# A change to a kernel

A Trainium2 kernel in raw Bass. Each change is traced through the code before it is run; then its result is given, and at the end why.

## The inputs

From the reference program:

~~~python
kernel_name = 'mk_lm_tower_d1_tok_ids1024_r4_4f51e9'
~~~

The reference program's inputs, by name, type and shape:

~~~text
x: int32 [8, 256]
L0_tok_level_emb: float32 [32, 256]
L0_attn_Wq: float32 [256, 256]
L0_attn_bq: float32 [256]
L0_attn_Wk: float32 [256, 256]
L0_attn_bk: float32 [256]
L0_attn_Wv: float32 [256, 256]
L0_attn_bv: float32 [256]
L0_attn_Wo: float32 [256, 256]
L0_attn_bo: float32 [256]
L0_attn_Er: float32 [512, 16]
L0_ffn_norm1_w: float32 [256]
L0_ffn_norm2_w: float32 [256]
L0_ffn_wq: float32 [256, 256]
L0_ffn_wk: float32 [256, 256]
L0_ffn_wv: float32 [256, 256]
L0_ffn_wo: float32 [256, 256]
L0_ffn_router_w: float32 [256, 8]
L0_ffn_sh_gate: float32 [256, 512]
L0_ffn_sh_up: float32 [256, 512]
L0_ffn_sh_down: float32 [512, 256]
L0_ffn_e_gate: float32 [8, 256, 512]
L0_ffn_e_up: float32 [8, 256, 512]
L0_ffn_e_down: float32 [8, 512, 256]
~~~

## The kernel

This version passes the check below. Parts that the changes do not touch are left out, as marked.

~~~python
import concourse.bass as bass
from concourse import mybir
from contextlib import ExitStack
F32 = mybir.dt.float32
F32R = mybir.dt.float32r
BF16 = mybir.dt.bfloat16
I32 = mybir.dt.int32
U32 = mybir.dt.uint32
ALU = mybir.AluOpType
ACT = mybir.ActivationFunctionType
AX = mybir.AxisListType
B, S, D = 8, 256, 256
T = B * S
H, DK = 16, 16
L = 32
E, F = 8, 512
P = 128
NT = T // P
DC = D // P
FC = F // P
QK_SCALE = 1.0 / DK ** 0.5
EMB_SCALE = 0.15
LN_EPS, RMS_EPS = 1e-5, 1e-6
LEFT = (0, 0, 1, 0, 2, 1)
RIGHT = (0, 1, 0, 2, 0, 1)
SLOTS = len(LEFT)
KP = SLOTS * DK
L3 = 3 * L
BP = 2
NPAIR = B // BP
QI = 16
# ... lines 32 to 37 stand in the diff
class Shared:
    pass
def names(n):
    return [str(i) for i in range(n)]
def first(i):
    return isinstance(i, int) and i == 0
class Chain:
    def __init__(self, eng, sem):
        self.eng, self.sem, self.base, self.k, self.trip, self.per = eng, sem, 0, 0, None, 0
    def enter(self, trip, per):
        self.base, self.k, self.trip, self.per = self.base + self.k, 0, trip, per
    def leave(self, trips):
        assert self.k == self.per, self.k
        self.base, self.k, self.trip = self.base + trips * self.per, 0, None
    def __call__(self, ins, apart=None):
        ins.then_inc(self.sem, 1)
        self.k += 1
        done = self.base + self.k
        self.eng.wait_ge(self.sem, done if self.trip is None else self.trip * self.per + done)
        if apart is not None:
            self.eng.sem_inc(apart)
def build_program(nc, a, outs):
    ctx = ExitStack()
    with ctx:
        def sem(name):
            return ctx.enter_context(nc.semaphore(name))
        def kept(name, shape, dt):
            return ctx.enter_context(nc.sbuf_tensor(name, shape, dt))
        g = Shared()
        g.sem = sem
        g.ps = ctx.enter_context(nc.psum_tensor("ps", [P, 8, 512], F32))
        g.identF = kept("identF", [P, P], F32)
        g.identB = kept("identB", [P, P], BF16)
# ... lines 71 to 77 stand in the diff
        g.XS = kept("XS", [P, NT, D], F32)
        g.pick = kept("pick", [P, 2, NT, E], F32)
        g.share = kept("share", [P, NT, 2], F32)
        g.LG = kept("LG", [P, NT, E], F32)
# ... lines 82 to 90 stand in the diff
                    return low.enter_context(nc.sbuf_tensor(name, shape, dt))
                g.WoT = lo("WoT", [P, DC, D], F32)
                g.R3 = lo("R3", [L3, D], BF16)
                g.OH3 = lo("OH3", [L3, (NPAIR + 1) * BP * S], BF16)
                g.ErT = lo("ErT", [KP, 2 * S], BF16)
                g.QT = lo("QT", [L, H, KP], BF16)
                g.ACP = lo("ACP", [L, H, L3], BF16)
# ... lines 98 to 104 left out
def split(eng, do, src, rest, rest2, out):
    do(eng.tensor_copy(out[0], src))
    do(eng.tensor_tensor(rest, src, out[0], ALU.subtract))
    do(eng.tensor_copy(out[1], rest))
    do(eng.tensor_tensor(rest2, rest, out[1], ALU.subtract))
    do(eng.tensor_copy(out[2], rest2))
def tables(nc, g, a):
    sem, ps = g.sem, g.ps
    s_in = [sem("in_" + n) for n in ("tok", "tab", "w", "er", "id", "wo", "bias")]
    s_dve, s_act, s_pool = sem("tab_dve"), sem("tab_act"), sem("tab_pool")
    s_lv, s_lvp, s_ln, s_xt, s_xtc, s_proj, s_sp, s_qkT, s_qkTc, s_ac, s_er, s_erT, s_idb, s_rs, s_zero = (
        sem("tab_" + n) for n in "levels levelsB norm xT xTc proj split qkT qkTc ac er erT idb rstd zero".split())
    with ExitStack() as c:
        def sb(n, sh, dt):
            return c.enter_context(nc.sbuf_tensor("t_" + n, sh, dt))
        tok, tokf = sb("tok", [B, S], I32), sb("tokf", [B, S], F32)
        acc, Dl, nD, rD, zer, lev = (sb(n, [B, S], F32) for n in ("acc", "Dl", "nD", "rD", "zer", "lev"))
        sel, lvl = sb("sel", [B, B, L3], F32), sb("lvl", [L3, 1], F32)
# ... lines 123 to 132 stand in the diff
        er, e1, e2 = sb("er", [P, 4, DK], F32), sb("e1", [P, 4, DK], F32), sb("e2", [P, 4, DK], F32)
# ... lines 134 to 140 stand in the diff
            @block.sync
            def _(sp):
                sp.dma_start(emb[:], a["emb"]).then_inc(s_in[1], 16)
                sp.dma_start(g.identF[:], a["ident"]).then_inc(s_in[4], 16)
                sp.dma_start(tok[:], a["x"]).then_inc(s_in[0], 16)
                sp.dma_start(sel[:], a["sel"]).then_inc(s_in[0], 16)
                sp.dma_start(lvl[:], a["lvl"]).then_inc(s_in[0], 16)
# ... lines 148 to 150 left out
                sp.dma_start(g.xs.rearrange("(n p r) d -> p n (r d)", r=3, p=P), zfill.unsqueeze(1).to_broadcast([P, SLOTS_X // 3, 3 * D])
# ... lines 152 to 154 left out
            def _(act):
                for n, w in enumerate((a["WqT"], a["WkT"], a["WvT"])):
                    act.dma_start(W[:, n], w).then_inc(s_in[2], 16)
                act.dma_start(bias[:], a["bias"]).then_inc(s_in[6], 16)
                act.dma_start(bo[:], a["bo"]).then_inc(s_in[6], 16)
                copy = lambda out, in_: nc.scalar.activation(out, in_, ACT.Copy)
                act.wait_ge(s_xt, 1)
                copy(xT[:], psf[:, 2048:2048 + DC * L].rearrange("p (c l) -> p c l", c=DC)).then_inc(s_xtc, 1)
                act.wait_ge(s_qkT, 1)
                for n in range(2):
                    copy(qkT[:, n].rearrange("p h l -> p (h l)"), ps[0:KP, 5 + n].bitcast(BF16)[:, 0:512]).then_inc(s_qkTc, 1)
                act.wait_ge(s_erT, 1)
                copy(g.ErT[:], ps[0:KP, 4].bitcast(BF16)[:, 0:512]).then_inc(s_act, 1)
# ... lines 168 to 188 left out
            def _(dve):
# ... lines 190 to 198 left out
                V.tensor_copy(g.identB[:], g.identF[:]).then_inc(s_idb, 1)
                V.tensor_scalar(g.negIB[:], g.identF[:], -1.0, None, ALU.mult).then_inc(s_idb, 1)
# ... lines 201 to 221 left out
                for n in range(SLOTS):
                    at = slice(n * DK, (n + 1) * DK)
# ... lines 224 to 236 left out
            def _(pe):
                mm = nc.tensor.matmul
# ... lines 239 to 268 left out
def level_attention(nc, g):
    sem, ps = g.sem, g.ps
    (s_evac, s_mx, s_tr, s_m, s_qp, s_qb, s_ap, s_ab, s_vp, s_vs, s_pv, s_ot, s_ms, s_apart) = (
        sem("la_" + n) for n in ("evac halfmax turned max q_made q_kept a_made a_kept "
                                 "v_made v_kept pv out init apart").split())
    s_built, s_ready, s_exp = ([sem("la_" + n + k) for k in names(2)] for n in ("built", "ready", "exp"))
    NS = 2 * STEPS
    UN = H // 2
    FIRST = ((6, 7), (2, 3))
    with ExitStack() as c:
        def sb(n, sh, dt):
            return c.enter_context(nc.sbuf_tensor("la_" + n, sh, dt))
        def flat(x, pattern):
            return x[:].rearrange(pattern)
        QB = flat(g.V2, "p t h d -> p (t h d)").bitcast(BF16)[0:KP].rearrange("p (f b h i) -> p f b h i", f=2, b=BP, h=H)
        AQ = flat(g.XS, "p t d -> p (t d)").bitcast(BF16)[0:L3].rearrange("p (f b h i) -> p f b h i", f=2, b=BP, h=H)
        rows = flat(g.HS, "p t d -> p (t d)")
        VW = BP * 2 * H * PADV
# ... lines 287 to 293 stand in the diff
            @block.gpsimd
            def _(pool):
                nc.gpsimd.memset(Vs[:, :, :, :, DK:PADV], 0.0).then_inc(s_ms, 1)
                pool.wait_ge(s_ms, 1)
                nc.gpsimd.memset(Vs[:, :, :, :, DK:DK + 1], 1.0).then_inc(s_ms, 1)
            @block.tensor
            def _(pe):
                mm = nc.tensor.matmul
                def make_unit(pair, half, u, made, banks=(6, 7), kept=None):
# ... lines 303 to 305 left out
                    rhs = OHq[:, bass.ds(pair, 1), :, half, :]
                    for k in range(2):
                        last = mm(ps[0:KP, banks[0], k * BP * P:(k + 1) * BP * P], g.QT[:, 2 * u + k], rhs, start=True, stop=True)
# ... lines 309 to 314 left out
                def build(pair, n, jh):
                    half, k = divmod(n % NS, STEPS)
                    q0 = k * QI
                    if n >= 2:
                        pe.wait_ge(s_exp[jh], pair * NS + n - 1)
                    bank = ps[:, 2 * (n % 2) + jh]
# ... lines 321 to 325 left out
                    for i in range(QI):
                        w0 = S - (half * P + q0 + i) + jh * P
                        last = mm(cols[:, :, i], g.ErT[:, w0:w0 + P], q[:, :, q0 + i], start=False, stop=False,
                                  skip_group_check=True)
                    last.then_inc(s_built[jh], 1)
# ... lines 331 to 335 left out
                def subtract_max(pair, n):
                    pe.wait_ge(s_m, pair * NS + n + 1)
                    for jh in range(2):
# ... lines 339 to 341 left out
                        last.then_inc(s_ready[jh], 1)
                def make_values(pair, b):
                    pe.wait_ge(s_vs, pair * BP + b + 1)
                    pe.wait_ge(s_ot, pair * 4 + 1)
# ... lines 346 to 349 left out
                def weigh_values(pair, half, b, groups):
                    if groups[0] == 0:
                        for jh in range(2):
                            pe.wait_ge(s_exp[jh], pair * NS + (half + 1) * STEPS)
                        pe.wait_ge(s_vs, pair * BP + BP + 1)
                        pe.wait_ge(s_ot, pair * 4 + half * 2 + b + 1)
# ... lines 356 to 361 left out
                    if groups[-1] == NG - 1:
                        last.then_inc(s_pv, 1)
# ... lines 364 to 393 left out
            def _(act):
                def keep_unit(half, u, made, bank=7):
                    act.wait_ge(s_ap, made)
                    nc.scalar.activation(AQ[:, half, :, 2 * u:2 * u + 2], ps[0:L3, bank].rearrange("p (h b i) -> p b h i", h=2, b=BP),
                                         ACT.Copy).then_inc(s_ab, 1)
                def copy_half(pair, n):
                    act.wait_ge(s_built[0], pair * NS + n + 1)
                    nc.scalar.activation(SA[:, n % 2], ps[:, 2 * (n % 2)], ACT.Copy).then_inc(s_evac, 1)
                nc.scalar.activation(AQ[0:1, 0, 0, 0, 0:1], g.identF[0:1, 0:1], ACT.Copy).then_inc(s_ab, 1)
                nc.scalar.activation(Vs[0:1, 0, 0, 0, 0:1], g.identF[0:1, 0:1], ACT.Copy).then_inc(s_vs, 1)
                act.wait_ge(s_vs, 1)
# ... lines 405 to 408 left out
                with act.Fori(0, NPAIR) as pair:
                    for n in range(NS):
# ... lines 411 to 414 left out
                        if n < BP:
                            act.wait_ge(s_vp, pair * BP + n + 1)
                            nc.scalar.activation(Vs[:, n, :, :, 0:DK], ps[:, 5].rearrange("p (j h d) -> p j h d", j=2, h=H),
                                                 ACT.Copy).then_inc(s_vs, 1)
                        for jh in range(2):
                            act.wait_ge(s_ready[jh], pair * NS + n + 1)
                            nc.scalar.activation(PT[:, half, jh, :, k * QI:(k + 1) * QI],
                                                 ps[:, 2 * (n % 2) + jh].rearrange("p (h i) -> p h i", i=QI),
                                                 ACT.Exp, scale=QK_SCALE).then_inc(s_exp[jh], 1)
# ... lines 424 to 426 left out
            def _(dve):
# ... lines 428 to 431 left out
                def keep_out(pair, half, b):
                    dve.wait_ge(s_pv, pair * 4 + half * 2 + b + 1)
                    nc.vector.tensor_copy(g.OT[:, bass.ds(pair * 4 + b * 2 + half, 1)], ps[:, 5].rearrange("p (o g i) -> p o g i", o=1, g=NG)
                                          ).then_inc(s_ot, 1)
                nc.vector.memset(QB[0:1, 0, 0, 0, 0:1], 0.0).then_inc(s_qb, 1)
                nc.vector.memset(g.OT[0:1, 0, 0, 0:1], 0.0).then_inc(s_ot, 1)
                dve.wait_ge(s_qb, 1)
                dve.wait_ge(s_ot, 1)
# ... lines 440 to 446 left out
                with dve.Fori(0, NPAIR) as pair:
                    for n in range(NS):
                        half, k = divmod(n, STEPS)
                        dve.wait_ge(s_tr, pair * NS + n + 1)
                        nc.vector.reduce_max(m[:, n % 2], XT.rearrange("p (q j) -> p q j", q=4), AX.X).then_inc(s_m, 1)
# ... lines 452 to 460 left out
GT = 2
GN = NT // GT
GC = GT * P
def pe_turn_rows(nc, pe, g, s, i):
    pe.wait_ge(s.ots, i + 1)
    if not first(i):
        pe.wait_ge(s.at, i)
    for k in range(GT):
        for grp in range(NG):
            last = nc.tensor.transpose(g.ps[:, k, grp * P:(grp + 1) * P], s.OTs[:, k, grp], g.identF[:])
    last.then_inc(s.rows, 1)
def pe_turn_att(nc, pe, g, s, i):
    pe.wait_ge(s.at, i + 1)
# ... lines 474 to 479 left out
def act_keep_att(nc, act, g, s, i, s_h):
# ... lines 481 to 483 left out
    nc.scalar.activation(s.ATT[:], g.ps[:, 2].rearrange("p (c t) -> p c t", c=DC), ACT.Copy).then_inc(s.attc, 1)
def dve_fetch_sums(nc, dve, g, s, i):
    nc.vector.tensor_copy(s.OTs[:], g.OT[:, bass.ds(i * GT, GT)]).then_inc(s.ots, 1)
def dve_divide_heads(nc, dve, g, s, i):
    dve.wait_ge(s.rows, i + 1)
    if not first(i):
        dve.wait_ge(s.at, i)
    rows = g.ps[:, 0:GT].rearrange("p k (h d) -> p (k h) d", d=PADV)
    nc.vector.reciprocal(s.rec[:], rows[:, :, DK]).then_inc(s.recip, 1)
# ... lines 493 to 495 left out
    nc.vector.tensor_tensor(s.AT[:].rearrange("p k (h d) -> p (k h) d", d=DK), rows[:, :, 0:DK],
                            s.rec[:].unsqueeze(2).to_broadcast([P, GT * H, DK]), ALU.mult).then_inc(s.at, 1)
def head_buffers(g, c, nc, tag):
    def sb(n, sh):
        return c.enter_context(nc.sbuf_tensor(tag + n, sh, F32))
    s = Shared()
    s.OTs, s.AT, s.ATT, s.rec = sb("OTs", [P, GT, NG, P]), sb("AT", [P, GT, D]), sb("ATT", [P, DC, GC]), sb("rec", [P, GT * H])
    s.ots, s.rows, s.recip, s.at, s.att, s.attc = (g.sem(tag + n) for n in ("ots", "rows", "recip", "at", "att", "attc"))
    return s
def project(nc, g, a):
    sem, ps = g.sem, g.ps
    (s_h, s_hs, s_var, s_rs, s_x, s_ms, s_r2, s_hn, s_ht, s_htc, s_moved, s_v, s_vk, s_dv, s_half, s_apart) = (
        sem("pj_" + n) for n in "h hs var rs x ms r2 hn ht htc moved v vkept dve half apart".split())
    s_q, s_hi, s_r1, s_mi, s_lo = ([sem("pj_" + n + k) for k in "qk"] for n in ("made_", "high_", "rest_", "mid_", "low_"))
    with ExitStack() as c:
        def sb(n, sh, dt):
            return c.enter_context(nc.sbuf_tensor("pj_" + n, sh, dt))
        s = head_buffers(g, c, nc, "pj_")
        st, mv, half = sb("st", [P, GT, 6], F32), sb("mv", [P, GT, 8], F32), sb("half", [P, GT], F32)
        hn, hT = sb("hn", [P, GT, D], F32), sb("hT", [P, DC, GC], F32)
        w1 = sb("w1", [P, D], F32)
# ... lines 517 to 523 stand in the diff
                sp.dma_start(w1[:], a["w1"]).then_inc(s_moved, 16)
                for n, w in enumerate((a["wq"], a["wk"], a["wv"])):
                    sp.dma_start(W[:, n], w).then_inc(s_moved, 16)
# ... lines 527 to 539 stand in the diff
            def _(pool):
                nc.gpsimd.memset(half[:], -0.5).then_inc(s_half, 1)
                pool.wait_ge(s_half, 1)
                def powers(t):
                    pool.wait_ge(s_var, t + 1)
                    nc.gpsimd.tensor_tensor(mv[:, :, 3], mv[:, :, 2], half[:], ALU.pow).then_inc(s_rs, 1)
                    pool.wait_ge(s_ms, t + 1)
                    nc.gpsimd.tensor_tensor(mv[:, :, 5], mv[:, :, 4], half[:], ALU.pow).then_inc(s_r2, 1)
                def low(i, n):
                    pool.wait_ge(s_mi[n], i + 1)
                    nc.gpsimd.tensor_tensor(parts[:, n, 2], r1[:, n], parts[:, n, 1], ALU.subtract).then_inc(s_lo[n], 1)
                powers(0)
                with pool.Fori(0, GN - 1) as t:
# ... lines 553 to 555 left out
                for n in range(2):
                    low(GN - 1, n)
            @block.tensor
            def _(pe):
                mm = nc.tensor.matmul
# ... lines 561 to 594 left out
                pe.wait_ge(s_moved, 64)
# ... lines 596 to 613 left out
            def _(act):
                def copy(out, in_):
                    return nc.scalar.activation(out, in_, ACT.Copy)
                def residual(i):
                    act.wait_ge(s_h, i + 1)
                    copy(g.HS[:, bass.ds(i * GT, GT)], ps[:, 3].rearrange("p (k d) -> p k d", d=D)).then_inc(s_hs, 1)
                def turned(i):
                    act.wait_ge(s_ht, i + 1)
                    copy(hT[:], ps[:, 4].rearrange("p (c t) -> p c t", c=DC)).then_inc(s_htc, 1)
                def high(i, n):
                    act.wait_ge(s_q[n], i + 1)
                    act.wait_ge(s_moved, i * 32 + 64)
                    copy(parts[:, n, 0], ps[:, 5 + n]).then_inc(s_hi[n], 1)
                def mid(i, n):
                    act.wait_ge(s_r1[n], i + 2)
                    copy(parts[:, n, 1], r1[:, n]).then_inc(s_mi[n], 1)
                def value(i):
                    act.wait_ge(s_v, i + 1)
                    copy(g.V2[:, bass.ds(i * GT, GT)], ps[:, 7].rearrange("p (k h d) -> p k h d", h=H, d=DK)).then_inc(s_vk, 1)
# ... lines 633 to 657 left out
            def _(dve):
                V = nc.vector
                do = Chain(dve, s_dv)
                def rest(i, n):
                    dve.wait_ge(s_hi[n], i + 1)
                    V.tensor_tensor(r1[:, n], ps[:, 5 + n], parts[:, n, 0], ALU.subtract).then_inc(s_r1[n], 1)
# ... lines 664 to 685 left out
                for n in range(2):
                    V.memset(parts[0:1, n, 0, 0:1], 0.0).then_inc(s_r1[n], 1)
# ... lines 688 to 694 left out
                dve.wait_ge(s_moved, 64)
# ... lines 696 to 705 left out
                    rest(t, 1)
                with dve.Fori(0, GN - 3) as t:
                    do.enter(t, 2 + 2 * GT)
                    trip(t, True, True)
                do.leave(GN - 3)
                trip(GN - 3, True, False)
# ... lines 712 to 844 stand in the diff
        sem("rt_" + n) for n in "in h x2 var r2 hn ht htc h2 logits lkept dve half kept apart".split())
    with ExitStack() as c:
        def sb(n, sh, dt):
            return c.enter_context(nc.sbuf_tensor("rt_" + n, sh, dt))
        s = head_buffers(g, c, nc, "rt_")
        st, mv, half = sb("st", [P, GT, 6], F32), sb("mv", [P, GT, 6], F32), sb("half", [P, GT], F32)
        X2, hn, hT = sb("X2", [P, GT, D], F32), sb("hn", [P, GT, D], F32), sb("hT", [P, DC, GC], F32)
        w2, W, rw = sb("w2", [P, D], F32), sb("W", [P, DC, D], F32), sb("rw", [P, DC, E], F32)
        with nc.Block() as block:
            @block.sync
            def _(sp):
                for o, i in ((W, a["wo"]), (w2, a["w2"]), (rw, a["rw"])):
# ... lines 857 to 861 left out
            def _(pool):
                nc.gpsimd.memset(half[:], -0.5).then_inc(s_half, 1)
                pool.wait_ge(s_half, 1)
                with pool.Fori(0, GN) as t:
# ... lines 866 to 868 left out
                    nc.gpsimd.tensor_copy(g.XS[:, bass.ds(t * GT, GT)], hn[:]).then_inc(s_kept, 1)
            @block.tensor
            def _(pe):
                mm = nc.tensor.matmul
# ... lines 873 to 886 left out
                def logits(i):
# ... lines 888 to 892 left out
                    last.then_inc(s_lg, 1)
# ... lines 894 to 913 left out
            def _(act):
                def turned(i):
                    act.wait_ge(s_ht, i + 1)
                    nc.scalar.activation(hT[:], ps[:, 4].rearrange("p (c t) -> p c t", c=DC), ACT.Copy).then_inc(s_htc, 1)
                    act.wait_ge(s_htc, i + 1)
                    nc.scalar.activation(g.H2T[:, :, bass.ds(i * GC, GC)], hT[:], ACT.Copy).then_inc(s_h2, 1)
# ... lines 920 to 928 left out
            def _(dve):
                V = nc.vector
                do = Chain(dve, s_dv)
                def moments(i):
# ... lines 933 to 935 left out
                    V.tensor_tensor(X2[:], ps[:, 3].rearrange("p (k d) -> p k d", d=D), g.XS[:, bass.ds(i * GT, GT)], ALU.add).then_inc(s_x2, 1)
# ... lines 937 to 951 left out
                def keep_logits(i):
                    dve.wait_ge(s_lg, i + 1)
                    V.tensor_copy(g.LG[:, bass.ds(i * GT, GT)], ps[:, 5, 0:GT * E].rearrange("p (k e) -> p k e", e=E)).then_inc(s_lgk, 1)
# ... lines 955 to 971 left out
                with dve.Fori(0, GN - 3) as t:
                    do.enter(t, 3 + 2 * GT)
                    trip(t, True, True)
                do.leave(GN - 3)
                trip(GN - 3, True, False)
                trip(GN - 2, False, False)
                keep_logits(GN - 1)
def experts(nc, g, a, outs):
    sem, ps = g.sem, g.ps
    (s_hid, s_sil, s_act_, s_y, s_acc, s_out, s_c, s_m, s_cnt, s_dv, s_pos, s_sc) = (
        sem("ex_" + n) for n in "hidden silu act y acc out consts member count dve places scattered".split())
# ... lines 983 to 989 stand in the diff
    s_o = [sem("out" + n) for n in names(2)]
    NS = SLOTS_X
    with ExitStack() as c:
        def sb(n, sh, dt):
            return c.enter_context(nc.sbuf_tensor("ex_" + n, sh, dt))
        WG, WU, WD = sb("WG", [P, E, DC, F], F32), sb("WU", [P, E, DC, F], F32), sb("WD", [P, E, FC, D], F32)
        SG, SU, SD = g.SG, g.SU, g.SD
        sil, hidS = sb("sil", [P, 2, 512], F32), sb("hidS", [P, FC, 512], F32)
        v8, ix, es = sb("v8", [P, NT, E], F32), sb("ix", [P, NT, E], U32), sb("es", [P, NT, E], F32)
        fx, p, ed, iota = sb("fx", [P, NT, 2], F32), sb("p", [P, NT, 4], F32), sb("ed", [P, NT], F32), sb("iota", [P, E], F32)
        before, ones, place, tile_no = sb("before", [P, P], F32), sb("ones", [P, P], BF16), sb("place", [P, E, NT], F32), sb("tile_no", [1, NS, E], F32)
        befB, mem = sb("befB", [P, P], BF16), sb("mem", [P, E, NT], BF16)
        tot, run, cnt, base = sb("tot", [P, E, NT], F32), sb("run", [P, E, NT], F32), sb("cnt", [P, E], F32), sb("base", [P, E], F32)
        zer, tl, incl, cmp_ = sb("zer", [P, E * NT], F32), sb("tl", [P, E], F32), sb("incl", [P, E], F32), sb("cmp", [P, E, NT], F32)
        pos, pp, pf, pidx = sb("pos", [P, E, NT], F32), sb("pp", [P, NT, E], F32), sb("pf", [P, 2, NT], F32), sb("pidx", [P, 2, NT], U32)
        ce, ef, eid = sb("ce", [1, NS, E], F32), sb("ef", [1, NS], F32), sb("eid", [1, NS], I32)
# ... lines 1006 to 1008 left out
        G = hidS[:].rearrange("p r (n d) -> p r n d", n=2)
        ov = outs.rearrange("(t p) d -> t p d", p=P)
        with nc.Block() as block:
            @block.sync
            def _(sp):
                for o, i in ((before, "before"), (place, "place"), (tile_no, "tile_no"), (iota, "iota")):
# ... lines 1015 to 1021 stand in the diff
                def load_slot(s, n):
                    sp.wait_ge(s_xT, s - 1)
                    sp.dma_start(XR[:, n], g.xs[bass.ds(s * P, P)]).then_inc(s_x[n], 16)
                def store_slot(s, n):
                    sp.wait_ge(s_yk, s + 2)
                    sp.dma_start(g.ys[bass.ds(s * P, P)], Y[:, n]).then_inc(s_yst[n], 16)
                load_slot(2, 0)
                with sp.Fori(0, NS // 2 - 1) as t:
# ... lines 1030 to 1038 left out
            def _(pool):
                pool.wait_ge(s_pos, 1)
                for t in range(NT):
                    for n in range(2):
                        nc.gpsimd.indirect_dma_start(out=g.xs, out_offset=bass.IndirectOffsetOnAxis(ap=pidx[:, n, t:t + 1], axis=0),
                                                     in_=g.XS[:, t], in_offset=None).then_inc(s_sc, 16)
                for n in range(2):
                    pool.wait_ge(s_yst[n], (NS - n + 1) // 2 * 16 + 16)
                for t in range(NT):
                    if t >= RING:
                        pool.wait_ge(s_fin, 2 * (t - RING + 1))
                    for n in range(2):
                        nc.gpsimd.indirect_dma_start(out=G[:, t % RING, n], out_offset=None, in_=g.ys,
                                                     in_offset=bass.IndirectOffsetOnAxis(ap=pidx[:, n, t:t + 1], axis=0)).then_inc(s_ga[t % RING], 16)
            @block.tensor
            def _(pe):
                mm = nc.tensor.matmul
# ... lines 1056 to 1064 left out
                def down(tg):
# ... lines 1066 to 1068 left out
                    for k in range(4):
                        for f in range(FC):
                            last = mm(ps[:, 4 + k // 2, (k % 2) * D:(k % 2 + 1) * D], hidS[:, f, k * P:(k + 1) * P], SD[:, f], start=f == 0, stop=f == 3)
# ... lines 1072 to 1074 left out
                for tg in range(4):
                    if tg < 3:
                        up(tg + 1, (0,))
                    down(tg)
                    if tg == 0:
                        pe.wait_ge(s_m, 2)
                        memf = mem[:].rearrange("p e t -> p (e t)")
                        mm(ps[:, 7, 0:P], befB[:], memf, start=True, stop=True)
                        mm(ps[:, 7, P:2 * P], ones[:], memf, start=True, stop=True).then_inc(s_cnt, 1)
# ... lines 1084 to 1091 stand in the diff
                    pe.wait_ge(s_x[x_done[0]], x_done[1])
                    if x_done[2]:
                        pe.wait_ge(s_xTc, s)
                    for cc in range(DC):
                        last = nc.tensor.transpose(ps[:, 6, cc * P:(cc + 1) * P], XR[:, x_done[0], cc * P:(cc + 1) * P], g.identF[:])
                    last.then_inc(s_xT, 1)
                def gate_up(s, n, e):
                    pe.wait_ge(s_xTc, s + 1)
                    for w, bk, s_done in ((flatG, 0, s_g), (flatU, 2, s_u)):
                        for cc in range(DC):
                            last = mm(ps[:, bk + n], xT[:, n, cc], w[:, bass.ds(e + cc * F, F)], start=cc == 0, stop=cc == 1)
# ... lines 1103 to 1132 left out
            def _(act):
                A = nc.scalar.activation
                for n in range(4 * FC):
                    if n == FC:
                        act.wait_ge(s_d, 1)
                        A(es[:], es[:], ACT.Exp).then_inc(s_e, 1)
                        act.wait_ge(s_dd, 1)
                        A(ed[:], ed[:], ACT.Exp).then_inc(s_ee, 1)
# ... lines 1141 to 1143 left out
                    A(sil[:, n % 2], ps[:, 2 * (n % 2)], ACT.Silu).then_inc(s_sil, 1)
                def rows_gate(s, n):
                    act.wait_ge(s_xT, s + 1)
                    A(xT[:, n], ps[:, 6, 0:D].rearrange("p (c i) -> p c i", c=DC), ACT.Copy).then_inc(s_xTc, 1)
                    act.wait_ge(s_g, s + 1)
                    A(sl[:, n], ps[:, n], ACT.Silu).then_inc(s_si, 1)
# ... lines 1150 to 1157 left out
            def _(dve):
# ... lines 1159 to 1173 left out
                def picks():
                    V.tensor_tensor(es[:], v8[:], v8[:, :, 0:1].to_broadcast([P, NT, E]), ALU.subtract).then_inc(s_d, 1)
# ... lines 1176 to 1259 left out
def kernel(**inputs):
# ... lines 1261 to 1263 left out
    def given(name):
        return np.asarray(inputs[name])
    def rows(w):
        return np.ascontiguousarray(w.reshape(DC, P, -1).transpose(1, 0, 2))
    sel = np.zeros((B, B, L3), np.float32)
    sel[np.arange(B), np.arange(B)] = 1
    arrays = dict(
        before=np.triu(np.ones((P, P), np.float32), 1),
        place=np.ascontiguousarray(np.broadcast_to(P * np.arange(NT, dtype=np.float32), (P, E, NT))),
        tile_no=np.repeat(np.arange(SLOTS_X, dtype=np.float32), E).reshape(1, SLOTS_X, E),
        x=given("x"), sel=sel, lvl=(np.arange(L3) % L).astype(np.float32)[:, None].copy(),
        iota=np.ascontiguousarray(np.broadcast_to(np.arange(E, dtype=np.float32), (P, E))),
        er=np.ascontiguousarray(given("L0_attn_Er")[::-1].reshape(4, P, DK).transpose(1, 0, 2)), emb=given("L0_tok_level_emb"),
        ident=np.eye(P, dtype=np.float32), bo=np.ascontiguousarray(np.broadcast_to(given("L0_attn_bo"), (L, D))),
        bias=np.ascontiguousarray(np.broadcast_to(np.stack([given("L0_attn_b" + k) for k in "qkv"]), (L, 3, D))),
# ... lines 1279 to 1285 stand in the diff
    aps = {n: nc.dram_tensor("in_" + n, v.shape, mybir.dt.from_np(v.dtype), kind="ExternalInput").ap() for n, v in arrays.items()}
    out = nc.dram_tensor("out", [T, D], F32, kind="ExternalOutput").ap()
    build_program(nc, aps, out)
    r = run_bass_kernel_spmd(nc, [{"in_" + n: v for n, v in arrays.items()}], core_ids=[0])
    return r.results[0]["out"].reshape(B, S, D)
~~~

## The check

Each version is built for the chip and then run in the instruction-level simulator with its race detector on. The run must end, and the outputs must be finite and agree with the reference within bounds. A version can fail by a data race, a semaphore race, a deadlock, NaN or inf, wrong values, a read of memory that it has not written, or a refusal by the build. The simulator fills memory that was never written with NaN and refuses most reads of bytes that still belong to an earlier tile.

## Change 1, to the kernel above

~~~diff
--- before.py
+++ after.py
@@ -32,6 +32,9 @@
 STEPS = P // QI
 COLS = BP * H * QI
 PADV = 32
+RB = 3
+ARENA = 4 * H * S
+QK_WORDS = RB * H * S
 SLOTS_X = (2 * T + E * (P - 1)) // P
 RING = 4
 NG = H // 4
@@ -71,7 +74,7 @@
         g.negIB = kept("negIB", [P, P], BF16)
         g.xs = nc.dram_tensor("expert_in", [SLOTS_X * P, D], F32, kind="Internal").ap()
         g.ys = nc.dram_tensor("expert_out", [SLOTS_X * P, D], F32, kind="Internal").ap()
-        g.qd = nc.dram_tensor("qk_parts", [2, 3, D, T], BF16, kind="Internal").ap()
+        g.qd = nc.dram_tensor("qk_parts", [2, B, 3, D, S], BF16, kind="Internal").ap()
         g.HS = kept("HS", [P, NT, D], F32)
         g.V2 = kept("V2", [P, NT, H, DK], F32)
         g.H2T = g.V2[:].rearrange("p t h d -> p (t h d)").rearrange("p (c t) -> p c t", c=DC)
@@ -82,9 +85,10 @@
         g.SG, g.SU = kept("SG", [P, DC, F], F32), kept("SU", [P, DC, F], F32)
         g.SD = kept("SD", [P, FC, D], F32)
         g.s_sw, g.s_zd = sem("shared_w"), sem("zeroed")
-        g.s_ld = [sem("fa_load" + n) for n in names(2)]
+        g.s_ld = [sem("fa_load" + n) for n in names(RB)]
         with ExitStack() as mid:
-            g.QK = mid.enter_context(nc.sbuf_tensor("QK", [KP, 2, 2, H, S], BF16))
+            g.A = mid.enter_context(nc.sbuf_tensor("arena", [P, ARENA], F32))
+            g.QK = g.A[0:KP + 1, 0:QK_WORDS].bitcast(BF16).rearrange("p (r k h t) -> p r k h t", r=RB, k=2, h=H)
             g.OT = mid.enter_context(nc.sbuf_tensor("OT", [P, NT, NG, P], F32))
             with ExitStack() as low:
                 def lo(name, shape, dt):
@@ -123,10 +127,9 @@
         emb, xt, bo = sb("emb", [L, D], F32), sb("xt", [L, D], F32), sb("bo", [L, D], F32)
         st, mv, half = sb("st", [L, 6], F32), sb("mv", [L, 4], F32), sb("half", [L, 1], F32)
         xT = sb("xT", [P, DC, L], F32)
-        W = sb("W", [P, 3, DC, D], F32)
+        W = g.A[:, 0:3 * DC * D].rearrange("p (n c d) -> p n c d", n=3, c=DC)
         zfill = g.SG[:].rearrange("p c f -> p (c f)")[:, 0:3 * D]
-        bias, tab = sb("bias", [L, 3, D], F32), sb("tab", [L, 3, D], F32)
-        r1, r2 = sb("r1", [L, 3, D], F32), sb("r2", [L, 3, D], F32)
+        bias, tab, r1, r2 = (g.A[0:L, (6 + 3 * k) * D:(9 + 3 * k) * D].rearrange("p (n d) -> p n d", n=3) for k in range(4))
         parts = [sb("part" + i, [L, 3, D], BF16) for i in names(3)]
         KT = sb("KT", [L, H, KP], BF16)
         qkT = sb("qkT", [KP, 2, H, L], BF16)
@@ -134,7 +137,7 @@
         eparts = [sb("epart" + i, [P, 4, DK], BF16) for i in names(3)]
         EP = sb("EP", [P, 4, SLOTS, DK], BF16)
         ac, a1, a2 = sb("ac", [L, H, L], F32), sb("a1", [L, H, L], F32), sb("a2", [L, H, L], F32)
-        rr, rr1, rr2 = sb("rr", [L, D], F32), sb("rr1", [L, D], F32), sb("rr2", [L, D], F32)
+        rr, rr1, rr2 = (g.A[0:L, (18 + k) * D:(19 + k) * D] for k in range(3))
         rparts = sb("rparts", [L, 3, D], BF16)
         psf = ps[:].rearrange("p a b -> p (a b)")
         with nc.Block() as block:
@@ -287,7 +290,7 @@
         Vs = rows[:, 0:VW].rearrange("p (b j h d) -> p b j h d", b=BP, j=2, h=H)
         SA, SM = (rows[:, VW + k * COLS:VW + (k + 1) * COLS].bitcast(BF16).rearrange("p (n c) -> p n c", n=2) for k in range(2))
         m = sb("m", [P, 2, 4], BF16)
-        PT = sb("PT", [P, 2, 2, BP * H, P], F32)
+        PT = g.A[:].rearrange("p (f j h i) -> p f j h i", f=2, j=2, h=BP * H)
         OHq = g.OH3[0:L].rearrange("p (q b f i) -> p q b f i", b=BP, f=2, i=P)
         XT = ps[:, 4].bitcast(BF16)[:, 0:512]
         with nc.Block() as block:
@@ -517,7 +520,7 @@
         W = sb("W", [P, 3, DC, D], F32)
         r1 = sb("r1", [P, 2, DC * GC], F32)
         parts = sb("parts", [P, 2, 3, DC * GC], BF16)
-        qd = g.qd.rearrange("k a (m p) t -> k p (a m) t", p=P)
+        qd = g.qd.rearrange("k b a (m p) t -> k p b (a m) t", p=P)
         with nc.Block() as block:
             @block.sync
             def _(sp):
@@ -527,13 +530,19 @@
                 def store(t):
                     for k in range(2):
                         sp.wait_ge(s_lo[k], t + 1)
-                        sp.dma_start(qd[k, :, :, bass.ds(t * GC, GC)], parts[:, k].rearrange("p a (m t) -> p (a m) t", m=DC)).then_inc(s_moved, 16)
+                        sp.dma_start(qd[k, :, bass.ds(t, 1)], parts[:, k].rearrange("p a (m t) -> p (a m) t", m=DC).unsqueeze(1)).then_inc(s_moved, 16)
                 for t in range(2):
                     store(t)
-                sp.wait_ge(s_moved, 64 + 2 * 32)
-                for b in range(2):
-                    load_packed(g, sp, b, b)
-                with sp.Fori(2, GN) as t:
+                for b in range(RB):
+                    sp.wait_ge(s_moved, 64 + (b + 2) * 32)
+                    if b == 0:
+                        load_packed(g, sp, 0, 0)
+                        store(2)
+                    elif b == 1:
+                        load_packed(g, sp, 1, 1)
+                        store(3)
+                load_packed(g, sp, 2, 2)
+                with sp.Fori(4, GN) as t:
                     store(t)
                 sp.wait_ge(s_moved, 64 + GN * 32)
             @block.gpsimd
@@ -712,133 +721,136 @@
                 trip(GN - 2, False, False)
                 for n in range(2):
                     rest(GN - 1, n)
-def load_packed(g, sp, b, par):
-    src = g.qd.rearrange("k a (h d) t -> k a d h t", d=DK)
+def load_packed(g, sp, b, ring):
     for k, side in enumerate((LEFT, RIGHT)):
         for n in range(SLOTS):
-            sp.dma_start(g.QK[n * DK:(n + 1) * DK, par, k], src[k, side[n], :, :, bass.ds(b * S, S)]).then_inc(g.s_ld[par], 16)
+            sp.dma_start(g.QK[n * DK:(n + 1) * DK, ring, k], g.qd[k, b, side[n]].rearrange("(d h) t -> d h t", h=H)).then_inc(g.s_ld[ring], 16)
 def full_attention(nc, g):
     sem, ps = g.sem, g.ps
-    (s_sc, s_max, s_lg, s_exp, s_pv, s_ot, s_vs, s_pad) = (sem("fa_" + n) for n in "scores max less exp pv out values pad".split())
+    (s_sc, s_max, s_mt, s_mtc, s_row, s_lg, s_exp, s_pv, s_ot, s_vs, s_pad) = (
+        sem("fa_" + n) for n in "scores max turned minus row less exp pv out values pad".split())
     s_ld, QK = g.s_ld, g.QK
     HP = H // 2
+    PAIRS = B * HP
+    HALF = HP // 2
+    LEAD = HP
+    LOADED = 2 * SLOTS * 16
     with ExitStack() as c:
         def sb(n, sh, dt):
             return c.enter_context(nc.sbuf_tensor("fa_" + n, sh, dt))
         m = sb("m", [P, 2, H, 2], BF16)
-        PT = sb("PT", [P, 2, 4, 2, S], F32)
+        MT = sb("MT", [H, 2, P], BF16)
+        PT = g.A[:, QK_WORDS:].rearrange("p (r k j i) -> p r k j i", r=2, k=4, j=2)
         Vs = sb("Vs", [P, 2, 2, H, PADV], F32)
+        MX = ps[0:H, 7].bitcast(BF16)[:, 0:P]
         with nc.Block() as block:
             @block.sync
             def _(sp):
-                with sp.Fori(0, B // 2 - 1) as t:
-                    for par in range(2):
-                        sp.wait_ge(s_lg, (2 * t + par + 1) * HP)
-                        load_packed(g, sp, 2 * t + 2 + par, par)
+                for b in range(RB, B):
+                    sp.wait_ge(s_lg, (b - RB + 1) * HP)
+                    load_packed(g, sp, b, b % RB)
             @block.tensor
             def _(pe):
                 mm = nc.tensor.matmul
-                def scores(b, par, h):
-                    if h >= 2:
-                        pe.wait_ge(s_max, b * H + h - 1)
-                    for half in range(2):
-                        last = mm(ps[:, h % 2, half * S:(half + 1) * S], QK[:, par, 0, h, half * P:(half + 1) * P], QK[:, par, 1, h],
-                                  start=True, stop=True)
-                    last.then_inc(s_sc, 1)
-                def less_max(b, par, hp):
-                    if hp >= 2:
-                        pe.wait_ge(s_exp, b * HP + hp - 1)
-                    pe.wait_ge(s_max, b * H + 2 * hp + 2)
+                def scores(x):
+                    b, hp = divmod(x, HP)
+                    if hp == 0:
+                        pe.wait_ge(s_ld[b % RB], (b // RB + 1) * LOADED)
+                    for h in (2 * hp, 2 * hp + 1):
+                        if b * H + h >= 2:
+                            pe.wait_ge(s_max, b * H + h - 1)
+                        for half in range(2):
+                            last = mm(ps[:, h % 2, half * S:(half + 1) * S], QK[0:KP, b % RB, 0, h, half * P:(half + 1) * P], QK[0:KP, b % RB, 1, h],
+                                      start=True, stop=True)
+                        last.then_inc(s_sc, 1)
+                def turn_max(q):
+                    b, hh = divmod(q, 2)
+                    pe.wait_ge(s_max, (q + 1) * H // 2)
+                    nc.tensor.transpose(MX, m[:, b % 2, hh * H // 2:(hh + 1) * H // 2].rearrange("p h f -> p (h f)"), g.identB[:]).then_inc(s_mt, 1)
+                def less_max(x):
+                    b, hp = divmod(x, HP)
+                    q = x // HALF
+                    if x % HALF == 0:
+                        pe.wait_ge(s_row, (q + 1) * 16)
+                    if x >= 2:
+                        pe.wait_ge(s_exp, x - 1)
                     for k in range(2):
                         h = 2 * hp + k
-                        bank = ps[:, 2 + 2 * (hp % 2) + k]
                         for jh in range(2):
-                            mm(bank[:, jh * S:(jh + 1) * S], QK[:, par, 1, h, jh * P:(jh + 1) * P], QK[:, par, 0, h],
-                               start=jh == 0, stop=False, skip_group_check=True)
-                        for jh in range(2):
-                            for half in range(2):
-                                at = jh * S + half * P
-                                last = mm(bank[:, at:at + P], m[:, par, h, half:half + 1].to_broadcast([P, P]), g.negIB[:],
-                                          start=False, stop=True, skip_group_check=True)
+                            last = mm(ps[:, 2 + 2 * (x % 2) + k, jh * S:(jh + 1) * S], QK[:, b % RB, 1, h, jh * P:(jh + 1) * P], QK[:, b % RB, 0, h],
+                                      start=True, stop=True)
                     last.then_inc(s_lg, 1)
-                def weigh(b, par, grp):
-                    pe.wait_ge(s_exp, b * HP + 2 * grp + 2)
-                    if grp % 2 == 0:
-                        pe.wait_ge(s_ot, b * 2 + grp // 2 + 1)
+                def weigh(y):
+                    b, grp = divmod(y, NG)
+                    if grp == 0:
+                        pe.wait_ge(s_vs, b + 1)
+                    pe.wait_ge(s_exp, 2 * y + 2)
+                    if y % 2 == 0 and y:
+                        pe.wait_ge(s_ot, y // 2)
                     for jh in range(2):
                         for k in range(4):
-                            last = mm(ps[32 * k:32 * k + PADV, 6 + grp // 2, (grp % 2) * S:(grp % 2 + 1) * S],
-                                      Vs[:, par, jh, 4 * grp + k], PT[:, grp % 2, k, jh], start=jh == 0, stop=jh == 1, skip_group_check=True)
+                            last = mm(ps[32 * k:32 * k + PADV, 6, (y % 2) * S:(y % 2 + 1) * S],
+                                      Vs[:, b % 2, jh, 4 * grp + k], PT[:, y % 2, k, jh], start=jh == 0, stop=jh == 1, skip_group_check=True)
                     last.then_inc(s_pv, 1)
-                def begin(b, par, loaded):
-                    pe.wait_ge(s_ld[par], loaded)
-                    for h in range(2):
-                        scores(b, par, h)
-                LOADED = 2 * SLOTS * 16
-                def sequence(t, par, more):
-                    b = 2 * t + par
-                    for h in (2, 3):
-                        scores(b, par, h)
-                    pe.wait_ge(s_vs, b + 1)
-                    for hp in range(HP):
-                        less_max(b, par, hp)
-                        for h in (2 * hp + 4, 2 * hp + 5):
-                            if h < H:
-                                scores(b, par, h)
-                        if hp % 2 == 0 and hp:
-                            weigh(b, par, hp // 2 - 1)
-                    if more:
-                        begin(b + 1, 1 - par, (t + 1 + par) * LOADED)
-                    weigh(b, par, NG - 1)
-                begin(0, 0, LOADED)
-                pe.wait_ge(s_pad, 2)
-                with pe.Fori(0, B // 2 - 1) as t:
-                    for par in range(2):
-                        sequence(t, par, True)
-                sequence(B // 2 - 1, 0, True)
-                sequence(B // 2 - 1, 1, False)
+                for x in range(LEAD):
+                    scores(x)
+                    if x == HALF:
+                        turn_max(0)
+                pe.wait_ge(s_pad, 3)
+                for x in range(PAIRS):
+                    less_max(x)
+                    if x + LEAD < PAIRS:
+                        scores(x + LEAD)
+                    if x % HALF == 0 and x // HALF + 1 < 2 * B:
+                        turn_max(x // HALF + 1)
+                    if x % 2 == 0 and x:
+                        weigh(x // 2 - 1)
+                weigh(PAIRS // 2 - 1)
             @block.gpsimd
             def _(pool):
+                nc.gpsimd.memset(QK[KP:KP + 1, :, 1].rearrange("p r h t -> p r (h t)"), 1.0).then_inc(s_pad, 1)
                 nc.gpsimd.memset(Vs[:, :, :, :, DK:PADV], 0.0).then_inc(s_pad, 1)
-                pool.wait_ge(s_pad, 1)
+                pool.wait_ge(s_pad, 2)
                 nc.gpsimd.memset(Vs[:, :, :, :, DK:DK + 1], 1.0).then_inc(s_pad, 1)
+                for b in range(B):
+                    if b >= 2:
+                        pool.wait_ge(s_pv, (b - 1) * NG)
+                    nc.gpsimd.tensor_copy(Vs[:, b % 2, :, :, 0:DK], g.V2[:, 2 * b:2 * b + 2]).then_inc(s_vs, 1)
             @block.scalar
             def _(act):
-                with act.Fori(0, B // 2) as t:
-                    for par in range(2):
-                        b = 2 * t + par
-                        nc.scalar.activation(Vs[:, par, :, :, 0:DK], g.V2[:, bass.ds(2 * b, 2)], ACT.Copy).then_inc(s_vs, 1)
-                        for hp in range(HP):
-                            act.wait_ge(s_lg, b * HP + hp + 1)
-                            if hp >= 4:
-                                act.wait_ge(s_pv, b * NG + hp // 2 - 1)
-                            grp, k = hp // 2, 2 * (hp % 2)
-                            nc.scalar.activation(PT[:, grp % 2, k:k + 2], ps[:, 2 + 2 * (hp % 2):4 + 2 * (hp % 2)].rearrange("p k (j i) -> p k j i", j=2),
-                                                 ACT.Exp, scale=QK_SCALE).then_inc(s_exp, 1)
+                def max_row(q):
+                    b, hh = divmod(q, 2)
+                    act.wait_ge(s_mt, q + 1)
+                    nc.scalar.activation(MT[:, q % 2], MX, ACT.Copy, scale=-1.0).then_inc(s_mtc, 1)
+                    act.wait_ge(s_mtc, q + 1)
+                    if q:
+                        act.wait_ge(s_row, q * 16)
+                    act.dma_start(QK[KP:KP + 1, b % RB, 0, hh * H // 2:(hh + 1) * H // 2].rearrange("p h (f i) -> p (h f) i", f=2),
+                                  MT[:, q % 2].unsqueeze(0)).then_inc(s_row, 16)
+                def keep_out(z):
+                    b, two = divmod(z, 2)
+                    act.wait_ge(s_pv, 2 * z + 2)
+                    nc.scalar.activation(g.OT[:, 2 * b:2 * b + 2, 2 * two:2 * two + 2], ps[:, 6].rearrange("p (g f i) -> p f g i", g=2, f=2),
+                                         ACT.Copy).then_inc(s_ot, 1)
+                max_row(0)
+                for x in range(PAIRS):
+                    act.wait_ge(s_lg, x + 1)
+                    y = x // 2
+                    if x % 2 == 0 and y >= 2:
+                        act.wait_ge(s_pv, y - 1)
+                    nc.scalar.activation(PT[:, y % 2, 2 * (x % 2):2 * (x % 2) + 2], ps[:, 2 + 2 * (x % 2):4 + 2 * (x % 2)].rearrange("p k (j i) -> p k j i", j=2),
+                                         ACT.Exp, scale=QK_SCALE).then_inc(s_exp, 1)
+                    if x % HALF == 0 and x // HALF + 1 < 2 * B:
+                        max_row(x // HALF + 1)
+                    if x % 4 == 0 and x:
+                        keep_out(x // 4 - 1)
+                keep_out(PAIRS // 4 - 1)
             @block.vector
             def _(dve):
-                def keep_out(b, x):
-                    dve.wait_ge(s_pv, b * NG + 2 * x + 2)
-                    nc.vector.tensor_copy(g.OT[:, bass.ds(2 * b, 2), 2 * x:2 * x + 2], ps[:, 6 + x].rearrange("p (g f i) -> p f g i", g=2, f=2)
-                                          ).then_inc(s_ot, 1)
-                for n in range(2):
-                    nc.vector.memset(m[0:1, n, 0, 0:1], 0.0).then_inc(s_ot, 1)
-                dve.wait_ge(s_ot, 2)
-                def sequence(t, par, before):
-                    b = 2 * t + par
-                    for h in range(H):
-                        dve.wait_ge(s_sc, b * H + h + 1)
-                        nc.vector.reduce_max(m[:, par, h], ps[:, h % 2].rearrange("p (f j) -> p f j", f=2), AX.X).then_inc(s_max, 1)
-                        if h == 1 and before:
-                            keep_out(b - 1, 1)
-                        if h == 13:
-                            keep_out(b, 0)
-                sequence(0, 0, False)
-                sequence(0, 1, True)
-                with dve.Fori(1, B // 2) as t:
-                    for par in range(2):
-                        sequence(t, par, True)
-                keep_out(B - 1, 1)
+                for x in range(B * H):
+                    b, h = divmod(x, H)
+                    dve.wait_ge(s_sc, x + 1)
+                    nc.vector.reduce_max(m[:, b % 2, h], ps[:, h % 2].rearrange("p (f j) -> p f j", f=2), AX.X).then_inc(s_max, 1)
 def route(nc, g, a):
     sem, ps = g.sem, g.ps
     (s_in, s_h, s_x2, s_var, s_r2, s_hn, s_ht, s_htc, s_h2, s_lg, s_lgk, s_dv, s_half, s_kept, s_apart) = (
@@ -983,7 +995,7 @@
     (s_xT, s_xTc, s_g, s_u, s_si, s_h, s_hT, s_hTc, s_yd, s_yk, s_fin) = (
         sem("slot_" + n) for n in "xT xTc gate up silu hid hidT hidTc down ykept sum".split())
     s_d, s_e, s_dd, s_ee = (sem("top_" + n) for n in "diff exp diff2 exp2".split())
-    s_w = [sem("ex_w" + n) for n in names(E)]
+    s_w = sem("ex_w")
     s_x = [sem("slot_x" + n) for n in names(2)]
     s_yst = [sem("slot_stored" + n) for n in names(2)]
     s_ga = [sem("pick" + n) for n in names(RING)]
@@ -1015,7 +1027,7 @@
                     sp.dma_start(o[:], a[i]).then_inc(s_c, 16)
                 for e in range(E):
                     for o, i in ((WG, "e_gate"), (WU, "e_up"), (WD, "e_down")):
-                        sp.dma_start(o[:, e], a[i][e].rearrange("(c p) f -> p c f", p=P)).then_inc(s_w[e], 16)
+                        sp.dma_start(o[:, e], a[i][e].rearrange("(c p) f -> p c f", p=P)).then_inc(s_w, 16)
                 sp.wait_ge(s_sc, NT * 2 * 16)
                 for n in range(2):
                     sp.dma_start(XR[:, n], g.xs[n * P:(n + 1) * P]).then_inc(s_x[n], 16)
@@ -1084,8 +1096,7 @@
                     if tg < 3:
                         up(tg + 1, range(1, FC))
                 pe.wait_ge(s_acc, 4)
-                for e in range(E):
-                    pe.wait_ge(s_w[e], 48)
+                pe.wait_ge(s_w, 48 * E)
                 pe.wait_ge(s_pos, 2)
                 flatG, flatU, flatD = (w[:].rearrange("p e c f -> p (e c f)") for w in (WG, WU, WD))
                 def turn_x(s, x_done):
@@ -1279,7 +1290,8 @@
         w1=np.ascontiguousarray(np.broadcast_to(given("L0_ffn_norm1_w"), (P, D))),
         w2=np.ascontiguousarray(np.broadcast_to(given("L0_ffn_norm2_w"), (P, D))),
         **{k + "T": rows(given("L0_attn_" + k).T) for k in ("Wq", "Wk", "Wv", "Wo")},
-        **{k: rows(given("L0_ffn_" + k)) for k in ("wq", "wk", "wv", "wo")},
+        **{k: rows(given("L0_ffn_" + k).reshape(D, H, DK).transpose(0, 2, 1).reshape(D, D)) for k in ("wq", "wk")},
+        **{k: rows(given("L0_ffn_" + k)) for k in ("wv", "wo")},
         rw=rows(given("L0_ffn_router_w")),
         **{k: given("L0_ffn_" + k) for k in ("sh_gate", "sh_up", "sh_down", "e_gate", "e_up", "e_down")})
     nc = bacc.Bacc("TRN2", target_bir_lowering=False, num_devices=1)
~~~

### Trace

1. The diff in order.
   - Constants RB=3, ARENA=4·16·256=16384, QK_WORDS=12288.
   - `g.qd` gains a batch axis.
   - `g.s_ld` grows to three semaphores.
   - `g.A` (fp32, [128,16384]) replaces QK. `g.QK` becomes a view on 97 partitions.
   - `tables`: W, bias, tab, r1, r2, rr, rr1, rr2 move into the arena.
   - `level_attention`: PT becomes the whole arena.
   - `project`: store layout, plus three early loads interleaved with stores.
   - `load_packed`: the new source split `(d h)`.
   - `full_attention`: unrolled. The max is transposed (MX, bank 7), copied to MT and sent by DMA to row 96 of QK. Values are copied by GpSimd and sums are kept by ScalarE from bank 6.
   - `experts`: one `s_w`.
   - Host: `wq` and `wk` columns are permuted.

2. Arena views. QK: 3·2·16·256 = 24576 bf16 = 12288 words. The full-attention PT is 2·4·2·256 = 4096 words, from 12288 to 16384, so the two are disjoint. Level PT: 2·2·32·128 = 16384, exact. In `tables`, W takes 3·2·256 = 1536 = 6D words, the four fp32 arrays run 6D–18D, and the rr arrays 18D–21D. No two overlap.

3. Does space hold in `tables`? In bytes:
   - Kept: 1024 (identities) + 49152 (HS, V2, XS) + 1664 (pick, share, LG) + 12288 (SG, SU, SD) = 64128. The arena adds 65536 and OT 32768, giving 162432.
   - Low: 2048 + 512 + OH3 (5·512·2 = 5120) + 1024 + 3072 + 3072 + V3 512 = 15360, giving 177792.
   - Locals: 8192 + 3076 + 3072 + 44 + 256 + 4608 + 3072 + 2048 + 768 + 384 + 768 + 6144 + 1536 = 33968.
   - Total: 211760.

   The Trainium skill's SBUF page gives about 208 KiB, 212992 bytes, usable. About 1 KiB remains, and rounding four tiny tensors costs under 100 bytes. The old level phase reached 64128+32768+32768+15360+65552 = 210576. `project` now needs 177792 + about 29.9K, which is comfortable. It fits, narrowly.

4. Project stores. Weight loads give `s_moved` 64 and each store 32. For b=0 the wait is 128, and only stores 0 and 1 are issued, so 128 means both landed. Load 0 and store(2) follow. For b=1 the wait is 160, the full total of three stores; then load 1 and store(3). For b=2 the wait is 192, then load 2. The Fori stores 4..7, and the closing wait is 320. GC = 256 = S, so store t is batch t, and later stores never touch batches 0..2. `high(i)` waits `i * 32 + 64`, the full count of stores before i. No stalemate: store(2) needs `s_lo` 3, and `high(2)` needs 128, both reachable.

5. Layout. `(a m)` merges because a steps 2·P·S. The new wq column is dk·16+h, and `load_packed` reads row `(d h)` into partition n·16+d, head h. Every slot gets the same head and dk for q and k.

6. QK ring. Batch b≥3 loads after `s_lg >= (b-2)*8`, that is, after less_max of pair 8(b-3)+7. The scores of batch b-3 precede it on TensorE, whose matmuls complete in order. PE waits `(b // RB + 1) * LOADED`: 192 for batches 0..2, 384 for 3..5, 576 for 6 and 7. Ring 0's 192 was met before load 3 could be issued. Scores of batch 3 appear at loop x=16, after less_max(16), while load 3 needs only `s_lg` 8. No cycle.

7. Who writes row 96? Side 1 gets 1.0 by GpSimd memset at partition 96, and `s_pad` 3 gates less_max. Loads write rows 0..95 only. Side 0 gets heads 0..7 from max_row(0) and 8..15 from max_row(1). less_max(0) waits `s_row` 16 and less_max(4) waits 32. For q=15, less_max(60) waits 256. For ring reuse, max_row(6) is issued at ACT x=20 after `s_lg` 21, and batch 0 ended at 8. Row 96 is never read unwritten.

8. MX and MT. turn_max(0) follows scores(4) and needs `s_max` 8, available from pairs 0..3. turn_max(q+1) follows less_max(4q), which waited `s_row` (q+1)·16, so ACT's read of MX is over. MT[q%2] is rewritten only after the q-1 DMA was issued, which had waited for q-2. One row DMA is in flight at a time, so the 16-counts are unambiguous. m[:, b%2] is rewritten for batch b+2 after scores emitted at x=8(b+1), beyond less_max(8b+4), which needed turn 2b+1.

9. Contents. m's 16 columns are (h f), and MX row h·2+f lands at head h, half f. `scale=-1.0` makes the row -max. Row 96 of K is one, so the 97-row product is k·q − max, the old result with the same bf16 max.

10. Is the DMA source legal? `MT[:, q % 2].unsqueeze(0)` has shape [1,16,128], with the partition step behind a dimension of size one. The Trainium skill's DMA page says an SBUF-side pattern whose non-leading dimension steps partitions mis-addresses, though its example has a real leading dimension. The same page's rules skip size-1 dimensions when choosing engines; it does not say what a unit leading dimension does to addressing. In logical shape the copy is sixteen rows into one contiguous run. This stays the main uncertainty, with no printed line showing a wrong address.

11. PSUM. Scores use banks 0 and 1, and head X waits `s_max` X-1. Pairs use banks 2–5 and wait `s_exp` x-1. In less_max the second `start=True` clears only bits of finished columns. weigh(y) uses bank 6: even y waits `s_ot` y/2, and odd y fills the other half before keep_out, which waits `s_pv` 2z+2. Each quadrant finishes its jh=0 and jh=1 pair before another start there. The PADV = 32 rows times four fill all partitions of OT.

12. PT and Vs. exp at x=4 waits `s_pv` 1, weigh(0), issued after less_max(2); weigh(0) needs `s_exp` 2. Middle: keep_out(3) at ACT x=16 waits `s_pv` 8, weigh(7), issued after less_max(16) and needing `s_exp` 16, already given. Last: weigh(31) needs `s_exp` 64, then keep_out(15) needs `s_pv` 32. For Vs, batch b waits `s_pv` (b-1)·4, the last weigh of b-2. The GpSimd copy touches SBUF only.

13. `s_w`: 24 loads of 16 make 384 = 48·8, the only total waited on. Semaphores: +1 ring, +3 in fa, −7 in experts.

14. Forecast: every ordering question has a closing wait. The riskiest new access is the row-96 DMA; its order is closed by `pe.wait_ge(s_row, (q + 1) * 16)`. Remaining doubt is that DMA's unit leading dimension and the space margin of about 1 KiB. A pass is the likelier result.

Verdict before the run: it passes the check (chance of passing: 76 in 100).

### Result

The version was refused by the build.

~~~text
ValueError: I-3931: neuron-cc cannot compile the DMA traced at kernel.py:828. Its source access pattern on fa_MT is [[1, 1], [256, 16], [1, 128]] ([step, count] in elements, after Bass reshaped it to match the other side), starting at element 0. Dim 0 has a step of 1, but dim 0 on SB visits partitions, which are 256 elements apart in this tensor. To stay inside one partition, make that partition dim 0 with a count of 1 and put the steps in later dims, for example tile[p : p + 1, :].rearrange("o (a b) -> o a b", b=...). To visit several partitions, step a multiple of 256 elements, or issue one DMA for each step of dim 0.
  line 1301, in kernel: r = run_bass_kernel_spmd(nc, [{"in_" + n: v for n, v in arrays.items()}], core_ids=[0])
~~~

## Trying a fix

Step 10 left open this fault: `unsqueeze(0)` gives `fa_MT` the source [[1, 1], [256, 16], [1, 128]], so its 16 partition steps of 256 stand in dim 1. Source and destination need matching shapes with legal dim 0. A DRAM bounce lets `MT` lead with partitions and `QK` with one.

~~~diff
--- before.py
+++ after.py
@@ -744,4 +744,5 @@
         Vs = sb("Vs", [P, 2, 2, H, PADV], F32)
         MX = ps[0:H, 7].bitcast(BF16)[:, 0:P]
+        max_rows = nc.dram_tensor("fa_max_rows", [H, P], BF16, kind="Internal").ap()
         with nc.Block() as block:
             @block.sync
@@ -772,5 +773,5 @@
                     q = x // HALF
                     if x % HALF == 0:
-                        pe.wait_ge(s_row, (q + 1) * 16)
+                        pe.wait_ge(s_row, (q + 1) * 32)
                     if x >= 2:
                         pe.wait_ge(s_exp, x - 1)
@@ -825,7 +826,9 @@
                     act.wait_ge(s_mtc, q + 1)
                     if q:
-                        act.wait_ge(s_row, q * 16)
+                        act.wait_ge(s_row, q * 32)
+                    act.dma_start(max_rows, MT[:, q % 2]).then_inc(s_row, 16)
+                    act.wait_ge(s_row, q * 32 + 16)
                     act.dma_start(QK[KP:KP + 1, b % RB, 0, hh * H // 2:(hh + 1) * H // 2].rearrange("p h (f i) -> p (h f) i", f=2),
-                                  MT[:, q % 2].unsqueeze(0)).then_inc(s_row, 16)
+                                  max_rows.unsqueeze(0)).then_inc(s_row, 16)
                 def keep_out(z):
                     b, two = divmod(z, 2)
~~~

The SBUF source now has its 16 partitions in dim 0, and the unit leading dimension stands only on DRAM and on row 96. ACT waits for `q * 32 + 16` before the second DMA; TensorE waits for both. No SBUF is added and the last count is 512. The remaining risk is a second fault hidden by the refusal, such as the narrow space margin or the untested matmul on 97 partitions, so a pass is likely but not certain. Chance of passing: 80 in 100.

The patched version failed with a data race.

~~~text
RaceCondition: Serialization hazard (Pool instruction with Q7 core 0 writing SBUF partitions 96-111 then Pool instruction with Q7 core 6 writing SBUF partitions 96-111): the earlier instruction is Pool instruction #65 and engine Pool is only synchronized with Pool instructions through #64 when the current instruction issues; two Q7 cores both reading, or both writing, the same 16 SBUF partitions at the same time can corrupt data and hang the Pool engine (seen on trn2 hardware). Make the Pool engine wait for the earlier instruction's completion before it issues the current one.
Earlier instruction:
I-3908 :  PL Memset out=[dt.bfloat16@arena_set+3149824:[[32768, 1], [8192, 3], [1, 4096]]] mode=Const constant=16256  update:S[fa_pad]++1
Current instruction:
I-3909 :  PL Memset out=[dt.float32@fa_Vs_set+16:[[2048, 128], [32, 64], [1, 16]]] mode=Const constant=0  update:S[fa_pad]++1
~~~

### A second try, on top of the first

The run shows the first fault gone: the build accepted the row DMAs, and a hazard that the refusal hid now shows. I-3908, Pool instruction #65, is the memset of `QK[KP:KP + 1, :, 1]`. Its operand starts at partition 96, so core 0 writes 96-111. I-3909 is the zero memset of `Vs`, which starts at partition 0, so core 6 writes 96-111. Pool is synchronized only through #64, because `pool.wait_ge(s_pad, 2)` comes after both. The change put the row-96 memset in front without a wait. Pool must wait for `s_pad` 1 between them. The third memset and the copies into `Vs` all start at partition 0, so each core keeps its own partitions and they need no such wait.

~~~diff
--- before.py
+++ after.py
@@ -811,4 +811,5 @@
             def _(pool):
                 nc.gpsimd.memset(QK[KP:KP + 1, :, 1].rearrange("p r h t -> p r (h t)"), 1.0).then_inc(s_pad, 1)
+                pool.wait_ge(s_pad, 1)
                 nc.gpsimd.memset(Vs[:, :, :, :, DK:PADV], 0.0).then_inc(s_pad, 1)
                 pool.wait_ge(s_pad, 2)
~~~

Pool now waits for the row-96 memset before it issues the first `Vs` memset, so cores 0 and 6 never write partitions 96-111 together. The memset waits for nothing, and the totals of 2 and 3 on `s_pad` stay as they were, so no deadlock arises. The remaining risk is a later fault in the row DMAs, the 97-partition matmul or the ring, none of which the stopped run is known to have reached. Chance of passing: 81 in 100.

The patched version passed the check.

The pass confirms that the two patches together clear both messages; the patched version was not run on a chip. Both cure the fault for the check. The DRAM bounce gives up the direct copy and holds ACT until its first half lands. Its ground, "need matching shapes", is unsupported, since the first message says "after Bass reshaped it to match the other side".

## Why change 1 failed

The rule that decides the refusal is in the message: dim 0 of an SBUF operand visits partitions. The DMA page of the Trainium skill gives its base, that the partition comes from dim 0 only.

The second rule concerns Pool. Its cores are counted from the operand's start partition, and nothing orders two cores but a wait or an explicit drain. Before the change no maximum went by DMA, and both memsets of `Vs` started at partition 0.

On a chip. The build refuses this version, so no program exists and nothing reaches a chip.

The trace in hindsight. Step 10 went wrong. It reached the right operand and cited the right rule, then set it aside because the page's "example has a real leading dimension". It never wrote out the steps of the pattern. The cited rule speaks of any non-leading dimension that steps whole partitions, whatever the count of dim 0, so step 10 was wrong that the page leaves a unit leading dimension open. The rule about size-1 dimensions concerns the choice of DMA engines, not addressing. Step 14 then listed this as leftover doubt and forecast a pass.

Step 7 named the memset at partition 96 and asked whether row 96 is written before it is read. It did not ask which Pool core writes it, or which core writes the same partitions in the next memset. So step 14's statement that every ordering question has a closing wait is false, as the first try's run shows.

The wait counts of steps 4, 6, 8 and 12 recount correctly.

To carry over. When a change adds a DMA that turns several SBUF partitions into one row, write out [step, count] for the SBUF side. If `unsqueeze(0)` moves the partition step out of dim 0, expect the build to refuse it even though the added dimension has count 1. When a Pool instruction starts at another partition than its neighbour, work out which core serves each partition. Where two different cores serve the same partitions, look for a wait between the two.
